# A change to a kernel

A Trainium2 kernel in raw Bass. Each change is traced through the code before it is run; then its result is given, and at the end why.

## The inputs

The reference program's inputs, by name, type and shape:

~~~text
x: float32 [4, 512, 512]
ctx_2048: float32 [4, 512, 512]
mask_BxS2_bk0: bool [4, 512]
L0_attn_q_w: float32 [512, 512]
L0_attn_q_b: float32 [512]
L0_attn_kv_w: float32 [1024, 512]
L0_attn_kv_b: float32 [1024]
L0_attn_o_w: float32 [512, 512]
L0_xattn_gamma: float32 []
L0_ffn_w_gate: float32 [2048, 512]
L0_ffn_w_up: float32 [2048, 512]
L0_ffn_w_down: float32 [512, 2048]
L1_attn_Wqkv: float32 [512, 1536]
L1_attn_bqkv: float32 [1536]
L1_attn_Wo: float32 [512, 512]
L1_attn_bo: float32 [512]
L1_ffn_gate_up_packed: int32 [2816, 64]
L1_ffn_gate_up_scales: float16 [4, 2816]
L1_ffn_down_packed: int32 [512, 176]
L1_ffn_down_scales: float16 [11, 512]
~~~

## The kernel

This version passes the check below. Parts that the changes do not touch are left out, as marked.

~~~python
from contextlib import ExitStack
import concourse.bass as bass
import numpy as np
from concourse import mybir
F32 = mybir.dt.float32
F32R = mybir.dt.float32r
BF16 = mybir.dt.bfloat16
F16 = mybir.dt.float16
I32 = mybir.dt.int32
U32 = mybir.dt.uint32
U8 = mybir.dt.uint8
U16 = mybir.dt.uint16
# ... lines 13 to 16 left out
B, S, D = 4, 512, 512
NT = S // P
NF = D // P
LOWEST = -3.0e38
LN_EPS = 1e-5
# ... lines 22 to 43 stand in the diff
    return last
def split_matmuls(pe, bank, lhs, rhs, tiles, before=None):
    steps = [(a, c, k) for a, c in PASSES for k in range(tiles)]
# ... lines 47 to 51 left out
def wait_apart(eng, past, *waits):
    eng.wait_ge(past, 1)
    for sem, value in waits:
        eng.wait_ge(sem, value)
def there(b, t):
    return 0 <= b * NT + t < B * NT
def wait_tile(eng, sem, b, t, per=1, k=None):
    if there(b, t):
        eng.wait_ge(sem, (b * NT + t) * per + (per if k is None else k))
# ... lines 61 to 68 left out
class Norm:
    def __init__(self, m, X):
        self.X = X
        self.stats = m.sbuf("stats", [P, NT, 6])
        self.mean_var = m.sbuf("mean_var", [P, NT, 2])
        self.var = m.sbuf("var_eps", [P, NT])
        self.rstd = m.sbuf("rstd", [P, NT])
        self.power = m.sbuf("power", [P, NT])
        self.power_set, self.summed, self.measured, self.averaged, self.var_ready, self.rstd_ready, self.normed = (
            m.sem(n) for n in ("power_set", "summed", "measured", "averaged", "var_ready", "rstd_ready", "normed"))
# ... lines 79 to 85 left out
    def variance(self, dve, b):
        dve.wait_ge(self.averaged, (b + 1) * NT)
        dve.tensor_scalar(self.var[:], self.mean_var[:, :, 1], LN_EPS, None, ALU.add).then_inc(self.var_ready, 1)
    def scale(self, dve, b, tiles=range(NT)):
# ... lines 90 to 96 left out
class TileNorm:
    def __init__(self, m, X):
        self.X = X
        self.stats = m.sbuf("stats", [P, NT, 6])
        self.mean_var = m.sbuf("mean_var", [P, NT, 2])
        self.var = m.sbuf("var_eps", [P, NT])
        self.rstd = m.sbuf("rstd", [P, NT])
        self.power = m.sbuf("power", [P, 1])
        self.power_set, self.summed, self.measured, self.averaged, self.var_ready, self.rstd_ready, self.normed = (
            m.sem(n) for n in ("power_set", "summed", "measured", "averaged", "var_ready", "rstd_ready", "normed"))
# ... lines 107 to 110 left out
    def statistics(self, dve, b, t):
# ... lines 112 to 119 left out
        dve.tensor_scalar(self.var[:, i:i + 1], self.mean_var[:, i, 1:2], LN_EPS, None,
                          ALU.add).then_inc(self.var_ready, 1)
    def root(self, pool, b, t):
# ... lines 123 to 125 left out
        wait_tile(pool, self.var_ready, b, t)
        pool.tensor_tensor(self.rstd[:, i:i + 1], self.var[:, i:i + 1], self.power[:], ALU.pow).then_inc(self.rstd_ready, 1)
    def scale(self, dve, b, t):
# ... lines 129 to 132 left out
        dve.tensor_scalar(self.tile(b, t), self.tile(b, t), self.mean_var[:, i, 0:1], self.rstd[:, i:i + 1],
# ... lines 134 to 143 stand in the diff
        bias_turned = m.sbuf("bias_turned", [P, NQ])
# ... lines 145 to 149 left out
        xT = m.sbuf("xT", [P, 2, NF, S], F32R)
        rot = m.sbuf("rot", [P, 2, 2, S])
        qk = m.sbuf("qk", [P, 2, S])
# ... lines 153 to 159 left out
        norm = Norm(m, X)
# ... lines 161 to 189 left out
        def freed(kind, b, i):
            return {"qk": (qk_rotated, b * NQ + i + 1), "fold": (fold_low, i + 1), "bias": (bias_kept, 1),
                    "v": (v_biased, b * NT + i + 1), "scores": (probs_ready, b * NT + i + 1),
# ... lines 193 to 199 stand in the diff
                sp.dma_start(x_raw[0][:, f], rows(xT_in[0])[:, f]).then_inc(xt_loaded[f], 16)
            for tile, source in ((bias[:], qk_bias), (bias_turned[:], qk_bias_turned), (cosT[:], cos), (sinT[:], sin),
                                 (v_column[:], v_bias)):
                sp.dma_start(tile, source).then_inc(consts, 16)
            for c in range(NF):
                sp.dma_start(columns(w_raw[1], c), columns(rows(qk_wT[1]), c)).then_inc(k_loaded[c], 16)
            sp.dma_start(v_raw, rows(v_w)).then_inc(v_loaded, 16)
            sp.dma_start(o_raw, rows(o_wT)).then_inc(o_loaded, 16)
            def x_in_place(b):
                sp.dma_start(X[:, b], rows(x_in[b])).then_inc(x_loaded[b], 16)
            sp.wait_ge(w_low, NQ)
            for f in range(NF):
                sp.dma_start(xt[:, f], rows(xT_in[1])[:, f]).then_inc(xt_loaded[f], 16)
            x_in_place(0)
            sp.wait_ge(x_low, NF)
            x_in_place(3)
            sp.wait_ge(bias_ready, 1)
            x_in_place(1)
            x_in_place(2)
            for b in range(2, B):
                sp.wait_ge(x_low, b * NF)
                for f in range(NF):
                    sp.dma_start(xt[:, f], rows(xT_in[b])[:, f]).then_inc(xt_loaded[f], 16)
        @block.gpsimd
        def _(pool):
            def add(b, o):
                pool.wait_ge(qk_rotated, b * NQ + o + 1)
                if b * NQ + o >= 2:
                    pool.wait_ge(qk_high, b * NQ + o - 1)
                    pool.wait_ge(qk_low, b * NQ + o - 1)
                if b and o < 2:
                    pool.wait_ge(v_low, b * NT)
                pool.tensor_tensor(qk[:, o % 2], rot[:, o % 2, 0], rot[:, o % 2, 1], ALU.add).then_inc(qk_summed, 1)
            def low(b, o):
                pool.wait_ge(qk_high, b * NQ + o + 1)
                pool.tensor_tensor(qkT[:, 1, o], qk[:, o % 2], qkT[:, 0, o].bitcast(F32), ALU.subtract).then_inc(qk_low, 1)
            for b in range(B):
                for o in range(NQ):
                    add(b, o)
                    if o >= 1:
                        low(b, o - 1)
                    if b and o == 5:
                        norm.root(pool, b - 1)
                low(b, NQ - 1)
            norm.root(pool, B - 1)
        @block.scalar
        def _(act):
# ... lines 247 to 298 left out
        def _(dve):
# ... lines 300 to 379 left out
        def _(pe):
# ... lines 381 to 393 left out
            def turn(b, t):
# ... lines 395 to 397 left out
                transpose_tiles(pe, banks[t], probs[:, t].rearrange("p (s n) -> p s n", s=NT), ident).then_inc(p_turned, 1)
# ... lines 399 to 413 left out
            for b in range(B):
# ... lines 415 to 433 left out
                for t in range(NT):
# ... lines 435 to 446 stand in the diff
        self.sums2 = m.sbuf("sums2", [P, 3])
        self.mean = m.sbuf("mean", [P, 3])
        self.rate = m.sbuf("rate", [P, 3])
        self.ones = m.sbuf("ones", [P, P])
        self.loaded = [m.sem(f"loaded_{n}") for n in range(12)]
        self.ones_set, self.summed, self.totals, self.spread, self.measured, self.rated, self.shifted, self.clipped, self.kept = (
            m.sem(n) for n in ("ones_set", "summed", "totals", "spread", "measured", "rated", "shifted", "clipped", "kept"))
        raw = [self.raw[n // 4][:, n % 4] for n in range(8)]
        self.chunks = raw + [raw[n] for n in (2, 3, 6, 7)]
        halves = [raw[n].bitcast(BF16)[:, h * self.CHUNK:(h + 1) * self.CHUNK] for n in (0, 1, 4, 5) for h in range(2)]
        self.homes = [self.first[:]] + halves[:7]
# ... lines 458 to 483 left out
    def keep(self, act, n, home=None):
# ... lines 485 to 491 stand in the diff
    ALL = PAIRS * TILES
# ... lines 493 to 496 left out
    SHIFT_AT = ((14, 2), (14, 7), (15, 6), (16, 2))
# ... lines 498 to 504 stand in the diff
        cH = m.sbuf("cH", [P, 2, NH, D], F32R)
# ... lines 506 to 514 left out
        gamma = m.sbuf("gamma", [P, 1])
        gamma_eye = m.sbuf("gamma_eye", [P, P])
        norm = TileNorm(m, X)
# ... lines 518 to 531 left out
        def turned_tile(n):
# ... lines 533 to 541 stand in the diff
                if g >= 2:
                    sp.wait_ge(stacked, g - 1)
                for half in range(2):
                    for h in range(NH):
                        to, at = slice(64 * half, 64 * half + 64), slice(64 * h, 64 * h + 64)
                        sp.dma_start(xd[to, g % 2, h], X[at, b, pair, :]).then_inc(loaded[g % 2], 16)
                        sp.dma_start(cd[to, g % 2, h],
                                     ctx_in[b, pair * P + 64 * h:pair * P + 64 * h + 64]).then_inc(loaded[g % 2], 16)
                if pair == 1:
                    if b >= 2:
                        sp.wait_ge(o_ready, (b - 1) * NT)
                    sp.dma_start(cT[:, b % 2], rows(ctxT_in[b])).then_inc(cT_loaded[b % 2], 16)
                if FIRST_LOAD <= g < FIRST_LOAD + 8:
                    weights.load(sp, g - FIRST_LOAD, w_ternary)
            for n in (8, 9):
                sp.wait_ge(weights.kept, n - 5)
# ... lines 558 to 563 stand in the diff
                slot = g % 2
# ... lines 565 to 582 left out
            stack(0)
            stack(1)
            for g in range(PAIRS):
# ... lines 586 to 596 stand in the diff
                    act.wait_ge(neg_ready, n + 1)
                    if n >= 4:
                        act.wait_ge(p_turned, n - 3)
                    act.activation(probs[:, n % 4], banks[n % 3][:], ACT.Exp, bias=neg[:, g % 2, k:k + 1],
                                   accum_out=total[:, g % 2, k:k + 1]).then_inc(probs_ready, 1)
                t = n - LAG
                if 0 <= t < ALL and t % TILES in BY_ACT:
                    act.wait_ge(p_turned, t + 1)
                    if t // TILES >= 2:
                        act.wait_ge(o_ready, t // TILES - 1)
                    to, source = turned_tile(t)
                    act.activation(to, source, ACT.Copy).then_inc(kept_by_act, 1)
                if k == 0 and g >= 2:
                    j = g - 2
                    act.wait_ge(spread_ready, j + 1)
                    if j >= 2:
                        act.wait_ge(scaled, j - 1)
                    act.activation(spread[:, j % 2], banks[7][:], ACT.Copy).then_inc(spread_kept, 1)
                if k in (3, 5) and FIRST_SUM <= g < FIRST_SUM + 8:
                    weights.sum(act, g - FIRST_SUM, (3, 5).index(k))
                if (g, k) in KEEP_AT:
# ... lines 618 to 623 stand in the diff
            for n in range((PAIRS - 1) * TILES + 29):
# ... lines 625 to 658 left out
                if (g, k) in CLIP_AT:
# ... lines 660 to 665 stand in the diff
                if n < ALL:
# ... lines 667 to 681 left out
                if 0 <= t < ALL:
# ... lines 683 to 685 left out
                    transpose_tiles(pe, banks[3 + t % 2], probs[:, t % 4].rearrange("p (l q) -> p l q", l=NF),
                                    ident).then_inc(p_turned, 1)
                if g >= 1 and k in (4, 6):
# ... lines 689 to 701 left out
                    if f0 == 2:
# ... lines 703 to 709 left out
                        for qq in range(NF):
                            for hh in range(NH):
                                at = slice(DH * hh, DH * hh + DH)
# ... lines 713 to 719 stand in the diff
    TILES = B * NT
    EPS = 1e-5
# ... lines 722 to 728 stand in the diff
# ... lines 729 to 747 left out
        norm = TileNorm(m, X)
# ... lines 749 to 751 left out
        had_loaded, eye_ready = m.sem("had_loaded"), m.sem("eye_ready")
# ... lines 753 to 768 left out
        for t in range(-1, TILES + 4):
# ... lines 770 to 773 left out
            if tile(t + 1):
                order.append(("qT", t + 1, 0))
# ... lines 776 to 778 left out
# ... lines 779 to 802 stand in the diff
# ... lines 803 to 851 left out
            for t in range(-1, TILES + 4):
# ... lines 853 to 858 stand in the diff
# ... lines 859 to 953 left out
            for t in range(-1, TILES + 4):
# ... lines 955 to 960 stand in the diff
# ... lines 961 to 976 left out
            def step(t):
# ... lines 978 to 1013 left out
                if tile(t - 3):
# ... lines 1015 to 1019 left out
                    for g in range(2):
                        pe.wait_ge(yT_ready, 2 * (t - 3) + g + 1)
                        for a in range(8 * g, 8 * g + 8):
                            last = pe.matmul(banks[4][:], yT[:, a], w_down[:, a], start=a == 0, stop=a == NA - 1)
                    last.then_inc(down_ready, 1)
            pe.wait_ge(had_loaded, 16)
# ... lines 1026 to 1032 stand in the diff
    SCALE = DH ** -0.5
    MASKED = -10000.0
    TILE = (3, 3, 3, 3, 2, 2, 2, 2, 1, 1, 0)
    FIRST = (0, 1, 2, 3, 0, 1, 2, 3, 0, 2, 0)
    HEADS = (1, 1, 1, 1, 1, 1, 1, 1, 2, 2, 4)
# ... lines 1038 to 1048 left out
    PARTS = ((0, 1, 0), (0, 0, 1))
# ... lines 1050 to 1056 stand in the diff
        bias = m.sbuf("bias", [P, 2 * NF])
# ... lines 1058 to 1060 left out
        mask = m.sbuf("mask", [P, P], I32)
        lowest = m.sbuf("lowest", [P, 1])
        xT = m.sbuf("xT", [P, 2, NF, S], F32R)
        v = m.sbuf("v", [P, NT, D])
        qk = m.sbuf("qk", [P, 2, 2, S], F32R)
# ... lines 1066 to 1072 left out
        count = m.sbuf("count", [P, NT * GH])
# ... lines 1074 to 1080 left out
        norm = Norm(m, X)
        flat = pT[:].rearrange("p r h t -> p (r h t)")
        bo = spread[:]
# ... lines 1084 to 1092 left out
            m.sem(n) for n in ("w_high", "w_low", "wo_loaded", "consts", "masks", "scaled_bias", "bias_ready", "bias_kept"))
# ... lines 1094 to 1100 stand in the diff
        weights_ready, counted, wholed, inverted, spread_ready, spread_kept = (
# ... lines 1102 to 1127 left out
        def tile(n):
            G, k = divmod(n, STEPS)
            i, h, heads = TILE[k], FIRST[k], HEADS[k]
            width = (i + 1) * P
            view = banks[n % 3][:, 0:heads * width].rearrange("p (h s) -> p h s", h=heads)
            return view, i, h, heads, slice(i * GH + h, i * GH + h + heads)
        def stack(eng, G, j, by):
            to, stacked = ((qS, q_stacked), (kS, k_stacked))[j]
            eng.wait_ge(qk_low, 2 * G + j + 1)
            if G >= 2 and j == 0:
                eng.wait_ge(scores_ready, (G - 1) * STEPS)
            for c, part in enumerate(PARTS[j]):
# ... lines 1140 to 1148 stand in the diff
                    stack(sp, 0, 0, 0)
                    stack(sp, 0, 1, 0)
                sp.dma_start(raw(n), piece(rows(wqkv), w, c)).then_inc(w_loaded[n], 16)
            sp.dma_start(w_o[:], rows(wo)).then_inc(wo_loaded, 16)
            for to, source in ((v_column[:], v_bias), (bo, bo_row.to_broadcast([P, D])),
                               (step_in[:], later[:, :, 0:LATER]), (own, own_head[0:LATER])):
                sp.dma_start(to, source).then_inc(consts, 16)
            for G in range(1, GROUPS):
                stack(sp, G, 0, 0)
# ... lines 1158 to 1163 stand in the diff
# ... lines 1164 to 1169 left out
            pool.tensor_copy(mask[:], wT[:, 0:P]).then_inc(masks, 1)
            stack(pool, 0, 0, 1)
# ... lines 1172 to 1177 stand in the diff
                    stack(pool, G, 0, 1)
                    stack(pool, G, 1, 1)
# ... lines 1180 to 1183 left out
                        pool.tensor_tensor(X[:, b, t, :], X[:, b, t, :], o_bias[:], ALU.add).then_inc(biased, 1)
# ... lines 1185 to 1190 stand in the diff
                act.wait_ge(x_turned, b * NF + f + 1)
                act.activation(xT[:, 0, f], banks[bank][:], ACT.Copy).then_inc(x_high, 1)
            def high(G, j):
                act.wait_ge(qk_ready, 2 * G + j + 1)
                if G:
                    for copies in (q_stacked, k_stacked)[j]:
                        act.wait_ge(copies, COPIES * G)
                act.activation(qk[:, j, 0], banks[6][:], ACT.Identity,
# ... lines 1199 to 1223 left out
            def exps(n):
                G = n // STEPS
                view, i, h, heads, columns = tile(n)
# ... lines 1227 to 1245 left out
            for n in range(GROUPS * STEPS + 10):
# ... lines 1247 to 1265 left out
                if G >= 1 and k == 0:
# ... lines 1267 to 1272 stand in the diff
                dve.tensor_tensor(xT[:, 1, f], banks[bank][:], xT[:, 0, f].bitcast(F32), ALU.subtract).then_inc(x_low, 1)
            def low(G, j):
                dve.wait_ge(qk_high, 2 * G + j + 1)
                dve.scalar_tensor_tensor(out=qk[:, j, 1], in0=banks[6][:], scalar=bias[:, j * NF + G % NF:j * NF + G % NF + 1],
                                         in1=qk[:, j, 0].bitcast(F32), op0=ALU.add, op1=ALU.subtract).then_inc(qk_low, 1)
# ... lines 1278 to 1297 left out
            def tops(n):
                G, k = divmod(n, STEPS)
                view, i, h, heads, columns = tile(n)
                own_tile = view[:, :, i * P:(i + 1) * P]
                dve.wait_ge(scores_ready, n + 1)
                if heads == 1:
                    dve.copy_predicated(own_tile[:, 0], mask[:], lowest[:, 0:1].to_broadcast([P, P])).then_inc(masked, 1)
                else:
                    dve.copy_predicated(own_tile, mask[:].unsqueeze(1).to_broadcast([P, heads, P]),
                                        lowest[:, 0:1].unsqueeze(1).to_broadcast([P, heads, P])).then_inc(masked, 1)
# ... lines 1308 to 1349 left out
            for n in range(GROUPS * STEPS + 11):
# ... lines 1351 to 1380 left out
                if 1 <= b < B:
                    if g == 1 and 7 <= k <= 10:
                        norm.statistics(dve, b - 1, k - 7)
                        if k == 10:
                            norm.variance(dve, b - 1)
# ... lines 1386 to 1392 left out
            norm.variance(dve, B - 1)
# ... lines 1394 to 1399 stand in the diff
                    pe.wait_ge(qk_low, 2 * (b * NF))
# ... lines 1401 to 1404 left out
                transpose_tiles(pe, banks[bank], X[:, b][:, :, f * P:(f + 1) * P], ident).then_inc(x_turned, 1)
# ... lines 1406 to 1440 left out
            def score(n):
                G, k = divmod(n, STEPS)
                view, i, h, heads, _ = tile(n)
# ... lines 1444 to 1521 left out
            for n in range(GROUPS * STEPS + 9):
# ... lines 1523 to 1545 left out
                if G < GROUPS:
# ... lines 1547 to 1553 left out
                    for f in range(NF):
                        if b + 1 < B and n - b * NF * STEPS == 2 * STEPS + TURN_X[f][0]:
# ... lines 1556 to 1570 stand in the diff
        self.size = m.sbuf("size", [P, self.NG, GW], U16)
        self.shift = m.sbuf("shift", [P, 1], I32)
        self.scales16 = m.sbuf("scales16", [P, self.NG * NI * 2], F16)
        self.scales = m.sbuf("scales", [P, self.NG, NI, 2])
        self.x_sorted = m.sbuf("x_sorted", [P, NT, D])
        self.loaded = [m.sem(f"loaded_{slot}") for slot in range(self.ROOM)]
        self.scales_loaded, self.scaled, self.shifts_set, self.fields, self.packed, self.unpacked, self.sorted_x = (
            m.sem(n) for n in ("scales_loaded", "scaled", "shifts_set", "fields", "packed", "unpacked", "sorted_x"))
# ... lines 1579 to 1585 left out
    def load_scales(self, sp, gu_scales):
        sp.dma_start(self.scales16[:], gu_scales).then_inc(self.scales_loaded, 16)
# ... lines 1588 to 1609 left out
# ... lines 1610 to 1616 stand in the diff
    KEYS_AT = (1, 1, 2, 2)
    VALUES_AT = (2, 2, 3, 3)
    DROP_AT = 1
# ... lines 1620 to 1626 stand in the diff
        values = m.sbuf("values", [P, 2, 2, NT, D], F32R)
        mask = m.sbuf("mask", [P, S], U8)
# ... lines 1629 to 1631 left out
        xT = m.sbuf("xT", [P, 2, 2, NF, P], F32R)
# ... lines 1633 to 1640 left out
        norm = TileNorm(m, X)
# ... lines 1642 to 1650 left out
        def tiles(bank):
            return bank[:].rearrange("p (k n) -> p k n", k=4)
# ... lines 1653 to 1661 stand in the diff
                sp.dma_start(raw_turned[:, k], rows(ctxT_in[b])[:, k]).then_inc(key_loaded[k], 16)
            def value_piece(b, k):
                sp.wait_ge(value_low, max(NT * (b - 1) + k + 1, 0))
                sp.dma_start(raw[:, k], rows(ctx_in[b])[:, k]).then_inc(value_loaded[k], 16)
            def load_mask(b):
                sp.wait_ge(drop_ready, b)
                sp.dma_start(mask[:], mask_in[b].to_broadcast([P, S])).then_inc(mask_loaded, 16)
# ... lines 1669 to 1681 left out
            for s in range(1, TILES):
# ... lines 1683 to 1690 left out
                for i in range(weights.ROOM, NI):
                    if CUT_AT[i - weights.ROOM] + 1 == s:
# ... lines 1693 to 1698 stand in the diff
                    pool.wait_ge(tops_ready, NT * (b - 1))
                    pool.wait_ge(bested, b - 1)
                pool.tensor_scalar(drop[:, b % 2], mask[:], DROPPED, -DROPPED, ALU.mult, ALU.add).then_inc(drop_ready, 1)
            def low(b, k):
                pool.wait_ge(value_high, NT * b + k + 1)
                pool.tensor_tensor(values[:, b % 2, 1, k], raw[:, k], values[:, b % 2, 0, k].bitcast(F32),
                                   ALU.subtract).then_inc(value_low, 1)
            pool.wait_ge(norm.power_set, 1)
            make_drop(0)
            for k in range(NT):
# ... lines 1709 to 1714 stand in the diff
                for piece in next_pieces(s, VALUES_AT):
# ... lines 1716 to 1721 stand in the diff
                    act.wait_ge(scores_ready, s - 1)
                act.activation(xT[:, s % 2, 0], tiles(banks[s % 2]), ACT.Copy).then_inc(x_high, 1)
            def p_highs(s):
# ... lines 1725 to 1727 left out
                act.activation(pT[:, s % 2, 0], tiles(banks[4 + s % 2]), ACT.Copy).then_inc(p_high, 1)
# ... lines 1729 to 1750 left out
            for s in range(TILES + 1):
# ... lines 1752 to 1763 left out
                if s in SORT_AT:
                    act.wait_ge(norm.normed, NT)
# ... lines 1766 to 1771 stand in the diff
                                  ALU.subtract).then_inc(x_low, 1)
            def p_lows(s):
                dve.wait_ge(p_high, s + 1)
                dve.tensor_tensor(pT[:, s % 2, 1], tiles(banks[4 + s % 2]), pT[:, s % 2, 0].bitcast(F32),
# ... lines 1776 to 1835 left out
# ... lines 1836 to 1841 stand in the diff
                transpose_tiles(pe, banks[s % 2], norm.tile(0, s).rearrange("p (k n) -> p k n", k=4), ident).then_inc(x_turned, 1)
            def turn_p(s):
# ... lines 1844 to 1846 left out
                transpose_tiles(pe, banks[4 + s % 2], probs[:, s % 2].rearrange("p (k n) -> p k n", k=4),
                                ident).then_inc(p_turned, 1)
# ... lines 1849 to 1866 left out
            for s in range(TILES + 1):
# ... lines 1868 to 1871 left out
                if s < TILES:
# ... lines 1873 to 1878 stand in the diff
        order[i] = 4 * (P * (i // 4) + np.arange(P)) + i % 4
    for i in range(8, NI):
# ... lines 1881 to 1887 stand in the diff
    STEPS = B * NI
# ... lines 1889 to 1895 stand in the diff
# ... lines 1896 to 1898 left out
        xT = m.sbuf("xT", [P, 2, NG, S], F32R)
# ... lines 1900 to 1906 left out
        norm = Norm(m, X)
# ... lines 1908 to 1922 left out
        def scale(n, g, half):
            return scales[:, g, n % NI, half:half + 1]
# ... lines 1925 to 1933 stand in the diff
                for t in range(NT):
                    sp.wait_ge(norm.normed, b * NT + t + 1)
                    sp.dma_start(rows(out[b])[:, t], X[:, b, t, :]).then_inc(stored, 16)
# ... lines 1937 to 1942 stand in the diff
# ... lines 1943 to 1947 left out
            def root(k):
                pool.wait_ge(norm.var_ready, k + 1)
                at = columns(ENDS[k])
                pool.tensor_tensor(norm.rstd[:, at], norm.var[:, at], norm.power[:, at], ALU.pow).then_inc(norm.rstd_ready, 1)
# ... lines 1952 to 1957 stand in the diff
# ... lines 1958 to 1968 left out
            for k in (B - 1, B):
# ... lines 1970 to 1975 stand in the diff
# ... lines 1976 to 1990 left out
            def x_highs(b):
                for g in range(NG):
                    act.wait_ge(x_turned, NG * b + g + 1)
                    act.activation(xT[:, 0, g], banks[4 + g][:], ACT.Copy).then_inc(x_high, 1)
# ... lines 1995 to 1997 left out
            def square(b, t):
                act.wait_ge(down_ready, NT * ((b + 1) * NI - 1) + t + 1)
# ... lines 2000 to 2005 left out
            for n in range(STEPS):
# ... lines 2007 to 2021 left out
                if i == NI - 1 and b + 1 < B:
                    x_highs(b + 1)
            high(STEPS - 1)
            for t in range(NT):
# ... lines 2026 to 2031 stand in the diff
# ... lines 2032 to 2054 left out
            def x_lows(b):
                for g in range(NG):
                    dve.wait_ge(x_high, NG * b + g + 1)
                    dve.tensor_tensor(xT[:, 1, g], banks[4 + g][:], xT[:, 0, g].bitcast(F32), ALU.subtract).then_inc(x_low, 1)
# ... lines 2059 to 2072 left out
            def mean(k):
                b, tiles = ENDS[k]
# ... lines 2075 to 2077 left out
            def add(k):
                b, tiles = ENDS[k]
# ... lines 2080 to 2083 left out
            def variance(k):
                b, tiles = ENDS[k]
# ... lines 2086 to 2088 left out
            def normalise(k):
                b, tiles = ENDS[k]
                for t in tiles:
                    dve.wait_ge(norm.rstd_ready, k + 1)
                    dve.tensor_scalar(X[:, b, t, :], X[:, b, t, :], norm.mean_var[:, t, 0:1], norm.rstd[:, t:t + 1],
                                      ALU.subtract, ALU.mult).then_inc(norm.normed, 1)
# ... lines 2095 to 2125 left out
            for k in (B - 1, B):
# ... lines 2127 to 2129 left out
                variance(k)
            for k in (B - 1, B):
# ... lines 2132 to 2137 stand in the diff
                else:
                    pe.wait_ge(up_rest, 3 * n + g)
            def turn_x(b):
                for g in range(NG):
                    if b:
                        up_emptied(b * NI - 1, g)
# ... lines 2144 to 2179 left out
            for n in range(STEPS):
# ... lines 2181 to 2194 left out
                else:
# ... lines 2196 to 2199 left out
                    if i == NI - 1 and b + 1 < B:
                        turn_x(b + 1)
                    if n > 1:
# ... lines 2203 to 2208 stand in the diff
        eye = ctx.enter_context(nc.sbuf_tensor("eye", [P, P], F32))
# ... lines 2210 to 2215 stand in the diff
                pool.memset(eye[:], 0.0).then_inc(eye_ready, 1)
                pool.wait_ge(eye_ready, 1)
# ... lines 2218 to 2240 stand in the diff
    angles = np.arange(S, dtype=np.float32)[None, :] * inv_freq.astype(np.float32)[:, None]
    cos, sin = np.cos(angles).astype(np.float32), np.sin(angles).astype(np.float32)
    return np.concatenate([cos, cos]), np.concatenate([-sin, sin])
def hadamard(n):
    h = np.ones((1, 1), np.float32)
    while h.shape[0] < n:
        h = np.block([[h, h], [h, -h]])
    return h
def causal_tables():
    later, own_head = np.zeros((P, NT - 1, P), np.float32), np.zeros((P, D), np.float32)
# ... lines 2251 to 2255 left out
def lay_out(a):
    cos, sin = (np.stack([t * np.float32(P ** -0.5), t], axis=1) for t in rope_tables())
    later, own_head = causal_tables()
    ca = np.ascontiguousarray
    qk_bias = np.concatenate([a["L0_attn_q_b"], a["L0_attn_kv_b"][:D]]).reshape(2 * NF, P)
# ... lines 2261 to 2285 left out
def kernel(**inputs):
# ... lines 2287 to 2290 left out
    ins = {name: nc.dram_tensor(f"in_{name}", a.shape, mybir.dt.from_np(a.dtype), kind="ExternalInput").ap()
# ... lines 2292 to 2296 left out
~~~

## The check

Each version is built for the chip and then run in the instruction-level simulator with its race detector on. The run must end, and the outputs must be finite and agree with the reference within bounds. A version can fail by a data race, a semaphore race, a deadlock, NaN or inf, wrong values, a read of memory that it has not written, or a refusal by the build. The simulator fills memory that was never written with NaN and refuses most reads of bytes that still belong to an earlier tile.

## Change 1, to the kernel above

~~~diff
--- before.py
+++ after.py
@@ -22,22 +22,22 @@
 ROUND = 1.5 * 2.0 ** 23
 PASSES = ((0, 0), (0, 1), (1, 0))
 class Memory:
-    def __init__(self, nc, ctx, stage):
-        self.nc, self.ctx, self.stage, self.sems = nc, ctx, stage, []
+    def __init__(self, nc, tiles, names, stage):
+        self.nc, self.tiles, self.names, self.stage, self.sems = nc, tiles, names, stage, []
     def sbuf(self, name, shape, dt=F32):
-        return self.ctx.enter_context(self.nc.sbuf_tensor(f"{self.stage}_{name}", shape, dt))
+        return self.tiles.enter_context(self.nc.sbuf_tensor(f"{self.stage}_{name}", shape, dt))
     def sem(self, name):
-        self.sems.append(self.ctx.enter_context(self.nc.semaphore(f"{self.stage}_{name}")))
+        self.sems.append(self.names.enter_context(self.nc.semaphore(f"{self.stage}_{name}")))
         return self.sems[-1]
-    def block(self):
-        self.ctx.callback(self.clear)
-        return self.ctx.enter_context(self.nc.Block())
-    def clear(self):
-        with self.nc.Block() as block:
-            @block.gpsimd
-            def _(pool):
-                for sem in self.sems:
-                    pool.sem_clear(sem)
+class Past:
+    def __init__(self, normed, names, sems):
+        self.normed, self.names, self.sems = normed, names, sems
+    def over(self, eng):
+        eng.wait_ge(self.normed, B * NT)
+    def clear(self, pool, variance):
+        pool.wait_ge(variance, 1)
+        for sem in self.sems:
+            pool.sem_clear(sem)
 def transpose_tiles(pe, bank, source, ident, tiles=4):
     for k in range(tiles):
         last = pe.transpose(bank[:, k * P:(k + 1) * P], source[:, k, :], ident)
@@ -134,10 +134,10 @@
                           ALU.subtract, ALU.mult).then_inc(self.normed, 1)
 def rows(ap):
     return ap.rearrange("(t p) n -> p t n", p=P)
-def rope_attention(nc, x_in, xT_in, qk_wT, v_w, o_wT, qk_bias, qk_bias_turned, v_bias, cos, sin, X, banks, ident):
+def rope_attention(nc, block, names, x_in, xT_in, qk_wT, v_w, o_wT, qk_bias, qk_bias_turned, v_bias, cos, sin, X, banks, ident):
     NQ = 2 * NF
     with ExitStack() as ctx:
-        m = Memory(nc, ctx, "rope")
+        m = Memory(nc, ctx, names, "rope")
         wT = m.sbuf("wT", [P, 2, NF, 2, D], F32R)
         fold = m.sbuf("fold", [P, 2, NF, D], F32R)
         bias = m.sbuf("bias", [P, NQ])
@@ -193,7 +193,6 @@
                     "out": (norm.summed, b * NT + i + 1)}[kind]
         def columns(tile, c):
             return tile[:, :, c * P:(c + 1) * P]
-        block = m.block()
         @block.sync
         def _(sp):
             for f in range(NF):
@@ -435,12 +434,13 @@
                     pe.wait_ge(p_low, b * NT + t + 1)
                     split_matmuls(pe, take("out", b, t), lambda a, k: pT[:, a, t, k * P:(k + 1) * P],
                                   lambda a, k: v[:, a, k], NT).then_inc(out_ready, 1)
+        return Past(norm.normed, names, m.sems)
 class TernaryWeights:
     FF = 4 * D
     CHUNK = FF
     EPS = 1e-5
-    def __init__(self, nc, ctx):
-        m = self.m = Memory(nc, ctx, "weights")
+    def __init__(self, nc, ctx, names):
+        m = self.m = Memory(nc, ctx, names, "weights")
         self.raw = [m.sbuf(f"raw{w}", [P, 4, self.CHUNK]) for w in range(2)]
         self.first = m.sbuf("first", [P, self.CHUNK], BF16)
         self.sums = m.sbuf("sums", [P, 3, 8])
@@ -485,7 +485,7 @@
         act.wait_ge(self.clipped, n + 1)
         act.wait_ge(self.kept, n)
         act.activation(self.homes[n] if home is None else home, self.chunks[n], ACT.Copy, bias=-ROUND).then_inc(self.kept, 1)
-def head_attention(nc, ctx_in, ctxT_in, gamma_in, w_ternary, weights, X, banks, ident):
+def head_attention(nc, block, names, past, ctx_in, ctxT_in, gamma_in, w_ternary, weights, X, banks, ident):
     DH, NH = 64, 2
     TILES = NH * NF
     PAIRS = B * NT
@@ -498,7 +498,7 @@
     CLIP_AT = ((14, 6), (15, 2), (15, 7), (16, 6))
     KEEP_AT = ((15, 5), (16, 1), (16, 3), (16, 6))
     with ExitStack() as ctx:
-        m = Memory(nc, ctx, "heads")
+        m = Memory(nc, ctx, names, "heads")
         xd = m.sbuf("xd", [P, 2, NH, D])
         cd = m.sbuf("cd", [P, 2, NH, D])
         xS = m.sbuf("xS", [P, 2, NH, D], F32R)
@@ -533,9 +533,9 @@
             g, k = divmod(n, TILES)
             h, q = divmod(k, NF)
             return (pT[:, g % 2, h, :, q * P:(q + 1) * P], banks[3 + n % 2][:].rearrange("p (l q) -> p l q", l=NF))
-        block = m.block()
         @block.sync
         def _(sp):
+            past.over(sp)
             sp.dma_start(gamma[:], gamma_in.to_broadcast([P, 1])).then_inc(gamma_loaded, 16)
             for g in range(PAIRS):
                 b, pair = divmod(g, NT)
@@ -558,6 +558,7 @@
                 weights.load(sp, n, w_ternary)
         @block.gpsimd
         def _(pool):
+            past.over(pool)
             pool.memset(weights.ones[:], 1.0).then_inc(weights.ones_set, 1)
             pool.wait_ge(norm.power_set, 1)
             def stack(g):
@@ -586,11 +587,14 @@
                 if g + 2 < PAIRS:
                     stack(g + 2)
                 add(g)
+                if g == 1:
+                    past.clear(pool, norm.var_ready)
                 if g >= 1:
                     norm.root(pool, 0, g - 1)
             norm.root(pool, 0, PAIRS - 1)
         @block.scalar
         def _(act):
+            past.over(act)
             for n in range(ALL + TILES + 1):
                 g, k = divmod(n, TILES)
                 if n < ALL:
@@ -618,6 +622,7 @@
                     weights.keep(act, KEEP_AT.index((g, k)))
         @block.vector
         def _(dve):
+            past.over(dve)
             norm.constants(dve)
             dve.wait_ge(gamma_loaded, 16)
             dve.tensor_scalar(gamma_eye[:], ident, gamma[:, 0:1], None, ALU.mult).then_inc(gamma_ready, 1)
@@ -660,6 +665,7 @@
                     weights.clip(dve, CLIP_AT.index((g, k)))
         @block.tensor
         def _(pe):
+            past.over(pe)
             for n in range(ALL + TILES):
                 g, k = divmod(n, TILES)
                 h, q = divmod(k, NF)
@@ -713,7 +719,8 @@
                                 one = inverse[:, j % 2, hh * NF + qq:hh * NF + qq + 1].to_broadcast([P, DH])
                                 last = pe.matmul(banks[7][at, qq * P:(qq + 1) * P], one, gamma_eye[:], start=True, stop=True)
                         last.then_inc(spread_ready, 1)
-def ternary_ffn(nc, w_ternary, weights, hadamard, X, banks, ident):
+        return Past(norm.normed, names, m.sems)
+def ternary_ffn(nc, block, names, past, w_ternary, weights, hadamard, X, banks, ident):
     FF = 4 * D
     NA = FF // P
     CH = FF // D
@@ -722,7 +729,7 @@
     QB = 128.0
     NORMAL = float(np.float32(1.0 / np.sqrt(FF)))
     with ExitStack() as ctx:
-        m = Memory(nc, ctx, "ternary")
+        m = Memory(nc, ctx, names, "ternary")
         w_down = m.sbuf("w_down", [P, NA, D], BF16)
         had = m.sbuf("had", [P, P])
         eye16 = m.sbuf("eye16", [P, P], BF16)
@@ -779,24 +786,28 @@
         def emptied(kind, t, i):
             return {"yT": (yT_ready, 2 * t + i + 1), "zT": (zT_ready, CH * t + i + 1), "y": (y_kept, CH * t + i + 1),
                     "qT": (qT_ready, t + 1)}[kind]
-        block = m.block()
         @block.sync
         def _(sp):
+            past.over(sp)
             sp.dma_start(had[:], hadamard).then_inc(had_loaded, 16)
             for n in (10, 11):
                 sp.wait_ge(weights.kept, n - 3)
                 weights.load(sp, n, w_ternary)
         @block.gpsimd
         def _(pool):
+            past.over(pool)
             for t in range(TILES + 4):
                 if tile(t):
                     pool.wait_ge(z_ready, CH * (t + 1))
                     if t >= 2:
                         pool.wait_ge(butterfly, 3 * (t - 1))
                     butterflies(pool, z[:, t % 2], z1[:, t % 2], 1).then_inc(first_done, 1)
+                if t == 3:
+                    past.clear(pool, norm.var_ready)
                 norm.root(pool, 0, t - 3)
         @block.scalar
         def _(act):
+            past.over(act)
             SUM_AT = ((0, 2), (0, 3), (1, 0), (1, 1), (1, 2), (1, 3), (2, 0), (2, 1))
             def silus(t, c):
                 if not tile(t):
@@ -853,6 +864,7 @@
                 step(t)
         @block.vector
         def _(dve):
+            past.over(dve)
             norm.constants(dve)
             dve.tensor_copy(eye16[:], ident).then_inc(eye_ready, 1)
             def quantized(t):
@@ -955,6 +967,7 @@
                 step(t)
         @block.tensor
         def _(pe):
+            past.over(pe)
             def take(*use):
                 n = place[use]
                 if n >= 3:
@@ -1026,7 +1039,8 @@
             pe.wait_ge(eye_ready, 1)
             for t in range(-1, TILES + 4):
                 step(t)
-def causal_attention(nc, wqkv, qk_bias, v_bias, wo, bo_row, later, own_head, X, banks, ident):
+        return Past(norm.normed, names, m.sems)
+def causal_attention(nc, block, names, past, gpsimd_copies, wqkv, qk_bias, v_bias, wo, bo_row, later, own_head, X, banks, ident):
     DH, GH = 32, 4
     GROUPS = B * NF
     STEPS = 11
@@ -1050,7 +1064,7 @@
     COPIES = 16 * 3 * GH // 2
     LATER = (NT - 1) * GH
     with ExitStack() as ctx:
-        m = Memory(nc, ctx, "causal")
+        m = Memory(nc, ctx, names, "causal")
         wH = m.sbuf("wH", [P, NF, 3 * D], F32R)
         wL = m.sbuf("wL", [P, NF, 3 * D], F32R)
         w_o = m.sbuf("w_o", [P, NF, D])
@@ -1094,7 +1108,7 @@
         x_turned, x_high, x_low, biased = (m.sem(n) for n in ("x_turned", "x_high", "x_low", "biased"))
         qk_ready, qk_high, qk_low, v_ready, v_kept, sums_ready, tails_kept = (
             m.sem(n) for n in ("qk_ready", "qk_high", "qk_low", "v_ready", "v_kept", "sums_ready", "tails_kept"))
-        q_stacked, k_stacked = ([m.sem(f"{x}_stacked_{by}") for by in ("sync", "gpsimd")] for x in "qk")
+        q_stacked, k_stacked = ([m.sem(f"{x}_stacked_by_sync"), by_gpsimd] for x, by_gpsimd in zip("qk", gpsimd_copies))
         scores_ready, masked, tops_ready, neg_ready, probs_ready, p_turned, kept_by_act, kept_by_dve = (
             m.sem(n) for n in ("scores_ready", "masked", "tops_ready", "neg_ready", "probs_ready", "p_turned",
                                "kept_by_act", "kept_by_dve"))
@@ -1140,9 +1154,9 @@
                 for h in (2 * by, 2 * by + 1):
                     eng.dma_start(to[DH * c:DH * c + DH, G % 2, h].bitcast(F32),
                                   qk[DH * h:DH * h + DH, j, part].bitcast(F32)).then_inc(stacked[by], 16)
-        block = m.block()
         @block.sync
         def _(sp):
+            past.over(sp)
             sp.dma_start(bias[:], qk_bias).then_inc(bias_loaded, 16)
             for n, (w, c) in enumerate(pieces):
                 if n == 4:
@@ -1158,6 +1172,7 @@
                 stack(sp, G, 1, 0)
         @block.gpsimd
         def _(pool):
+            past.over(pool)
             pool.memset(lowest[:], MASKED).then_inc(masks, 1)
             for i in range(NT):
                 pool.memset(count[:, i * GH:(i + 1) * GH], float(P * (NT - 1 - i))).then_inc(masks, 1)
@@ -1172,6 +1187,8 @@
             stack(pool, 0, 1, 1)
             for G in range(1, GROUPS + 1):
                 b, g = divmod(G, NF)
+                if G == NF + 3:
+                    past.clear(pool, norm.var_ready)
                 if b and g == 3:
                     norm.root(pool, b - 1)
                 if G < GROUPS:
@@ -1185,6 +1202,7 @@
             norm.root(pool, B - 1)
         @block.scalar
         def _(act):
+            past.over(act)
             act.wait_ge(bias_loaded, 16)
             act.activation(extra[:, 0:1], bias[:, 0:1], ACT.Exp).then_inc(warmed, 1)
             def x_highs(b, f, bank):
@@ -1267,6 +1285,7 @@
                     own_weights(G - 1)
         @block.vector
         def _(dve):
+            past.over(dve)
             norm.constants(dve)
             def x_lows(b, f, bank):
                 dve.wait_ge(x_high, b * NF + f + 1)
@@ -1394,6 +1413,7 @@
             norm.scale(dve, B - 1)
         @block.tensor
         def _(pe):
+            past.over(pe)
             w = (wH, wL)
             def turn_x(b, f, bank):
                 if b:
@@ -1556,15 +1576,16 @@
                             turn_x(b + 1, f, TURN_X[f][1])
             for t in range(NT):
                 output(B - 1, t, 6 + t % 2)
+        return Past(norm.normed, names, m.sems)
 GU = 1408
 NI = GU // P
 class Fp4Weights:
     UNPACK = 2.0 ** 14
     NG = 4
     ROOM = 3
-    def __init__(self, nc, ctx):
+    def __init__(self, nc, ctx, names):
         GW = 2 * P
-        m = self.m = Memory(nc, ctx, "fp4_weights")
+        m = self.m = Memory(nc, ctx, names, "fp4_weights")
         self.values = m.sbuf("values", [P, self.NG, NI, GW], F32R)
         self.raw = m.sbuf("raw", [P, self.NG, self.ROOM, GW], U16)
         self.bits = m.sbuf("bits", [P, 2, self.NG, GW], U16)
@@ -1610,7 +1631,7 @@
     def sort(self, act, b, t, X):
         act.activation(self.x_sorted[:, t].rearrange("p (g n j) -> p g n j", g=self.NG, n=4),
                        X[:, b, t, :].rearrange("p (g j n) -> p g n j", g=self.NG, n=4), ACT.Copy).then_inc(self.sorted_x, 1)
-def memory_attention(nc, ctx_in, ctxT_in, mask_in, weights, fp4_in, X, banks, ident):
+def memory_attention(nc, block, names, past, ctx_in, ctxT_in, mask_in, weights, fp4_in, X, banks, ident):
     SCALE = D ** -0.5
     DROPPED = 2.0 ** 105
     TILES = B * NT
@@ -1620,7 +1641,7 @@
     CUT_AT = (3, 4, 6, 7, 8, 10, 11, 12, 13, 14, 15)
     SORT_AT = (8, 9, 10, 11)
     with ExitStack() as stack:
-        m = Memory(nc, stack, "memory")
+        m = Memory(nc, stack, names, "memory")
         raw_turned = m.sbuf("raw_turned", [P, NF, S])
         raw = m.sbuf("raw", [P, NT, D])
         keys = m.sbuf("keys", [P, 2, 2, NF, S], F32R)
@@ -1653,9 +1674,9 @@
         def next_pieces(s, at):
             b, t = divmod(s, NT)
             return [(b + 1, k) for k in range(NT) if at[k] == t and b + 1 < B]
-        block = m.block()
         @block.sync
         def _(sp):
+            past.over(sp)
             gu_packed, gu_scales = fp4_in
             def key_piece(b, k):
                 sp.wait_ge(key_low, max(NF * (b - 1) + k + 1, 0))
@@ -1693,6 +1714,7 @@
                         weights.load(sp, i, gu_packed)
         @block.gpsimd
         def _(pool):
+            past.over(pool)
             def make_drop(b):
                 pool.wait_ge(mask_loaded, 16 * (b + 1))
                 if b >= 2:
@@ -1709,6 +1731,8 @@
                 low(0, k)
             for s in range(TILES + 2):
                 b, t = divmod(s, NT)
+                if s == 2:
+                    past.clear(pool, norm.var_ready)
                 norm.root(pool, 0, s - 2)
                 if t == DROP_AT and b + 1 < B:
                     make_drop(b + 1)
@@ -1716,6 +1740,7 @@
                     low(*piece)
         @block.scalar
         def _(act):
+            past.over(act)
             def x_highs(s):
                 act.wait_ge(x_turned, s + 1)
                 if s >= 2:
@@ -1766,6 +1791,7 @@
                     weights.sort(act, 0, SORT_AT.index(s), X)
         @block.vector
         def _(dve):
+            past.over(dve)
             def x_lows(s):
                 dve.wait_ge(x_high, s + 1)
                 dve.tensor_tensor(xT[:, s % 2, 1], tiles(banks[s % 2]), xT[:, s % 2, 0].bitcast(F32),
@@ -1836,6 +1862,7 @@
             norm.scale(dve, 0, TILES - 1)
         @block.tensor
         def _(pe):
+            past.over(pe)
             def turn_x(s):
                 if s >= 2:
                     pe.wait_ge(x_low, s - 1)
@@ -1873,6 +1900,7 @@
                     turn_p(s)
                 if s + 2 < TILES:
                     turn_x(s + 2)
+        return Past(norm.normed, names, m.sems)
 def hidden_order():
     order = np.empty((NI, P), np.int64)
     for i in range(8):
@@ -1881,7 +1909,7 @@
         order[i, :96] = 4 * (2 * P + np.arange(96)) + i - 8
         order[i, 96:] = 4 * (2 * P + 32 * (i - 8) + np.arange(32)) + 3
     return order
-def fp4_ffn(nc, weights, d_packed, d_scales, out, X, banks, ident):
+def fp4_ffn(nc, block, names, past, weights, d_packed, d_scales, out, X, banks, ident):
     UNPACK = 2.0 ** 14
     RMS_EPS = 1e-6
     NG = 4
@@ -1889,7 +1917,7 @@
     SLOTS = 3
     ENDS = [(b, range(NT)) for b in range(B - 1)] + [(B - 1, range(0, 2)), (B - 1, range(2, NT))]
     with ExitStack() as stack:
-        m = Memory(nc, stack, "fp4")
+        m = Memory(nc, stack, names, "fp4")
         wd = m.sbuf("wd", [P, 2, NI, D], F32R)
         d_raw = m.sbuf("d_raw", [P, 5, D], U16)
         d_scale = m.sbuf("d_scale", [P, 5, D], F16)
@@ -1925,9 +1953,9 @@
         def columns(end):
             b, tiles = end
             return slice(tiles.start, tiles.stop)
-        block = m.block()
         @block.sync
         def _(sp):
+            past.over(sp)
             sp.dma_start(d_raw[:], d_packed).then_inc(d_loaded, 16)
             sp.dma_start(d_scale[:], d_scales.to_broadcast([4, 32, 5, D])).then_inc(ds_loaded, 16)
             for b in range(B):
@@ -1937,6 +1965,7 @@
             sp.wait_ge(stored, 16 * B * NT)
         @block.gpsimd
         def _(pool):
+            past.over(pool)
             def low(n):
                 pool.wait_ge(h_high, n + 1)
                 pool.tensor_tensor(hT[:, n % SLOTS, 1], up[:, n % 2], hT[:, n % SLOTS, 0].bitcast(F32),
@@ -1952,6 +1981,8 @@
             pool.wait_ge(norm.power_set, 1)
             for n in range(STEPS):
                 b, i = divmod(n, NI)
+                if n == NI + 5:
+                    past.clear(pool, norm.var_ready)
                 if b and i == 5:
                     root(b - 1)
                 pool.wait_ge(gate_odd, 2 * n + 2)
@@ -1970,6 +2001,7 @@
                 root(k)
         @block.scalar
         def _(act):
+            past.over(act)
             def even(n, g):
                 if n >= 2:
                     act.wait_ge(h_ready, n - 1)
@@ -2026,6 +2058,7 @@
                 square(B - 1, t)
         @block.vector
         def _(dve):
+            past.over(dve)
             norm.constants(dve)
             def d_cut(i):
                 slot, parts = source(i)
@@ -2132,6 +2165,7 @@
                 normalise(k)
         @block.tensor
         def _(pe):
+            past.over(pe)
             def up_emptied(n, g):
                 if g == 0:
                     pe.wait_ge(up_first, n + 1)
@@ -2203,6 +2237,7 @@
                         down(n - 2, range(2, NT))
             down(STEPS - 2, range(NT))
             down(STEPS - 1, range(NT))
+        return Past(norm.normed, names, m.sems)
 def decoder_kernel(nc, ins, out):
     with ExitStack() as ctx:
         X = ctx.enter_context(nc.sbuf_tensor("X", [P, B, NT, D], F32))
@@ -2210,6 +2245,7 @@
         banks = [ctx.enter_context(nc.psum_tensor(f"bank{n}", [P, 512], F32)) for n in range(8)]
         ident = eye[:]
         eye_ready = ctx.enter_context(nc.semaphore("eye_ready"))
+        gpsimd_copies = [ctx.enter_context(nc.semaphore(f"{x}_stacked_by_gpsimd")) for x in "qk"]
         with nc.Block() as block:
             @block.gpsimd
             def _(pool):
@@ -2218,23 +2254,39 @@
                 pool.affine_select(out=eye[:], in_=eye[:], compare_op=ALU.not_equal, fill=1.0, base=0,
                                    pattern=[[-1, P]], channel_multiplier=1).then_inc(eye_ready, 1)
                 pool.wait_ge(eye_ready, 2)
-        i = ins
-        rope_attention(nc, i["x"], i["xT"], (i["q_wT"], i["k_wT"]), i["v_w"], i["o_wT"],
-                       i["qk_bias"], i["qk_bias_turned"], i["v_bias"], i["cos"], i["sin"], X, banks, ident)
-        with ExitStack() as shared:
-            weights = TernaryWeights(nc, shared)
-            shared.callback(weights.m.clear)
-            w_ternary = (i["w_gate"], i["w_up"], i["w_down"])
-            head_attention(nc, i["ctx"], i["ctxT"], i["gamma"], w_ternary, weights, X, banks, ident)
-            ternary_ffn(nc, w_ternary, weights, i["hadamard"], X, banks, ident)
-        causal_attention(nc, i["wqkv"], i["causal_bias"], i["causal_v_bias"], i["wo"], i["bo"], i["later"],
-                         i["own_head"], X, banks, ident)
-        with ExitStack() as shared:
-            weights = Fp4Weights(nc, shared)
-            shared.callback(weights.m.clear)
-            fp4_in = (i["gu_packed"], i["gu_scales"])
-            memory_attention(nc, i["ctx"], i["ctxT"], i["mask"], weights, fp4_in, X, banks, ident)
-            fp4_ffn(nc, weights, i["d_packed"], i["d_scales"], out, X, banks, ident)
+            @block.tensor
+            def _(pe):
+                pe.wait_ge(eye_ready, 2)
+            def names():
+                return ctx.enter_context(ExitStack())
+            i = ins
+            rope = rope_attention(nc, block, names(), i["x"], i["xT"], (i["q_wT"], i["k_wT"]), i["v_w"], i["o_wT"],
+                                  i["qk_bias"], i["qk_bias_turned"], i["v_bias"], i["cos"], i["sin"], X, banks, ident)
+            with ExitStack() as shared:
+                weight_names = names()
+                weights = TernaryWeights(nc, shared, weight_names)
+                w_ternary = (i["w_gate"], i["w_up"], i["w_down"])
+                heads = head_attention(nc, block, names(), rope, i["ctx"], i["ctxT"], i["gamma"], w_ternary, weights, X, banks, ident)
+                rope.names.close()
+                ternary = ternary_ffn(nc, block, names(), heads, w_ternary, weights, i["hadamard"], X, banks, ident)
+                heads.names.close()
+            ternary.sems += weights.m.sems
+            causal = causal_attention(nc, block, names(), ternary, gpsimd_copies, i["wqkv"], i["causal_bias"], i["causal_v_bias"], i["wo"], i["bo"],
+                                      i["later"], i["own_head"], X, banks, ident)
+            ternary.names.close()
+            weight_names.close()
+            with ExitStack() as shared:
+                weights = Fp4Weights(nc, shared, names())
+                fp4_in = (i["gu_packed"], i["gu_scales"])
+                memory = memory_attention(nc, block, names(), causal, i["ctx"], i["ctxT"], i["mask"], weights, fp4_in, X, banks, ident)
+                causal.names.close()
+                fp4 = fp4_ffn(nc, block, names(), memory, weights, i["d_packed"], i["d_scales"], out, X, banks, ident)
+                memory.names.close()
+        with nc.Block() as block:
+            @block.gpsimd
+            def _(pool):
+                for sem in [eye_ready] + gpsimd_copies + weights.m.sems + fp4.sems:
+                    pool.sem_clear(sem)
 def rope_tables():
     half = P // 2
     inv_freq = (np.float32(1.0) / np.float32(10000.0) ** (np.arange(half, dtype=np.float32) / np.float32(half)))
~~~

### Trace

1. Hunks in order.
- `Memory`: tiles and semaphores get separate stacks; `block()` and `clear()` go. New `Past`: `over` waits `normed >= B * NT` = 16; `clear` waits a variance semaphore >= 1, then runs `sem_clear` on `sems`.
- `rope_attention`: uses the caller's `block`, returns `Past(norm.normed, names, m.sems)`.
- `TernaryWeights`, `Fp4Weights`: take `names`.
- `head_attention`, `ternary_ffn`, `causal_attention`, `memory_attention`, `fp4_ffn`: `past.over` opens all five engines; `past.clear(pool, norm.var_ready)` stands at `g == 1`, `t == 3`, `G == NF + 3`, `s == 2`, `n == NI + 5`.
- `causal_attention`: `q_stacked[1]` and `k_stacked[1]` become the kernel-wide `gpsimd_copies`.
- `decoder_kernel`: one block for `eye` and six stages; `pe.wait_ge(eye_ready, 2)`; name stacks close one stage late; a last block clears the rest.
No shape, bank index or compute operand changes.

2. Removed blocks. Gone are the boundary after the `eye` block, five boundaries between stages, and the clearing blocks. In their place stand one PE wait and 25 waits on `normed`. SBUF tiles are opened and closed in the same order as before, so there is no space sum to form.

3. Does `normed` reach 16? `TileNorm.scale` ends in `.then_inc(self.normed, 1)` per tile, and heads, ternary and memory run 16 tiles: 16. `Norm.scale` has its body left out; it takes `tiles=range(NT)`, and fp4's consumers count this semaphore as `b * NT + t + 1`, which is 16 at b = 3, t = 3. In the printed lines DVE alone increments it, so a wait for 16 has one set of increments.

4. Who writes `eye` before its first read? Pool: `memset`, then `affine_select(...).then_inc(eye_ready, 1)`, value 2. PE waits for 2 ahead of rope's `transpose_tiles(pe, banks[t], ..., ident)`. DVE reads `ident` in heads (`gamma_eye`) and ternary (`eye16`) after `past.over(dve)`; rope's `normed` follows `out_ready`, a PE increment behind that wait. The chain holds. Rope's ACT and DVE bodies are left out.

5. Is the old stage finished at `normed == 16`, so that its SBUF bytes and banks can be reused? One engine at a time.
- Pool: rope ends with `norm.root(pool, B - 1)`, heads with `norm.root(pool, 0, PAIRS - 1)`, ternary at t = 18 with tile 15 (t = 19 is tile 16, outside `there`), causal with `norm.root(pool, B - 1)`, memory at s = 17 with tile 15. Each root increments `rstd_ready` and writes the `rstd` that the last scale reads.
- PE: the last matmuls (`out_ready`, `down_ready`, `output(B - 1, t, ...)`) feed the last tile. The Trainium skill, "PSUM — Partial Sum Buffer", states that matmuls start and complete in program order.
- ACT in heads: the loop ends at n = 136, g = 17, k = 0, j = 15, the copy of `banks[7]` with `spread_kept`; it belongs to pair 15 and lies upstream of that pair's scale.
- DVE: causal ends with `norm.scale(dve, B - 1)`, memory with `norm.scale(dve, 0, TILES - 1)`. The DVE tails of rope, heads and ternary are left out.
The tails listed in this step all sit upstream of the sixteenth increment.

6. Work that crosses a boundary. In heads, SP ends with `weights.load(sp, n, ...)` for n = 8, 9 after `weights.kept >= 3, 4`; these may be in flight when ternary starts. They land in `weights.chunks`, tiles of `shared`, which stays open through ternary, and they increment `weights.loaded[n]`, which is not in `heads.sems`. `weights.keep` at (16, 6) also writes a shared home and counts `kept`. In memory, `weights.load` and `weights.sort` write `Fp4Weights` tiles and count on `loaded` and `sorted_x`, alive until the final block. Nothing in flight touches a freed tile or a cleared semaphore.

7. Can a clear hang? Heads: g = 1 is followed by `norm.root(pool, 0, 0)`, whose `wait_tile` asks `var_ready >= 1`. Ternary t = 3 and memory s = 2 precede the same root of tile 0. Causal: G = 7 gives b = 1, g = 3, then `norm.root(pool, 0)`. Fp4: n = 16 gives b = 1, i = 5, then `root(0)` with `wait_ge(norm.var_ready, 1)`. In each case the added wait sits directly before the root that needs the same value, so no new cycle arises.

8. Can the clear of the old `normed` overtake an engine's `past.over`? `var_ready >= 1` comes from DVE after the first output tile, which passed through PE and ACT. SP is the engine to test; its wait is its first line. Heads: the `xd`/`cd` loads follow it and feed pair 0. Ternary: `had` follows it, and `pe.wait_ge(had_loaded, 16)` precedes every `step(t)`. Causal: `act.wait_ge(bias_loaded, 16)`. Memory: key and value pieces of batch 0. Fp4: `d_raw` feeds `wd` for the first down product. All five engines have passed the wait. Their older waits, such as SP's `x_low` waits in rope, come earlier in the same streams.

9. Late increments against the clear. An old semaphore with no final waiter, possibly `warmed` or `masked`, was incremented by an instruction ahead of that engine's `past.over`, a whole first tile of the next stage earlier. The Trainium skill, "PSUM — Partial Sum Buffer", calls the ScalarE, VectorE and GpSimdE queues strict FIFO; that is an order of the queue, and the waits on these semaphores are left out. The chain in step 8 runs through later completions of the same engines.

10. Reuse of semaphore numbers. `rope.names.close()` comes after heads is built, so ternary may take rope's numbers; they were cleared at heads g = 1, before Pool's roots for tiles 0 to 15, hence before heads' `normed == 16`, which every ternary engine awaits. Causal may take heads' numbers, cleared at ternary t = 3. `Fp4Weights` and memory may take ternary's and the ternary weights' numbers: `ternary.sems += weights.m.sems` runs before causal is built, and the clear at G = 7 precedes `norm.root(pool, B - 1)`. Fp4 may take causal's, cleared at s = 2. Each number is zero before first use, as the Trainium skill, "DMA: Bandwidth & Descriptors", requires of a DMA semaphore.

11. `gpsimd_copies`. Only causal uses them: `stack(pool, G, j, 1)` adds 3 parts × 2 heads × 16 = 96 per group, equal to `COPIES = 16 * 3 * GH // 2` = 96. They start at zero and are cleared in the last block.

12. End. SP waits `stored >= 256`; the last block clears `eye_ready`, `gpsimd_copies`, the fp4 weights' and fp4's semaphores. Memory's were cleared at n = 16. At most two stages and one weights set hold semaphores at once; the lists are partly left out, so the total cannot be formed.

13. Weighing. No printed line gives a certain fault. Possible ones, in order: a clear unordered with a stray increment (step 9), a tail instruction in omitted DVE or ACT code outside the `normed` chain (step 5), a refusal over semaphore count or repeated engine bodies in one block. The riskiest new access is `pool.sem_clear` of the old `normed` against SP's `past.over`; `pool.wait_ge(variance, 1)` closes it. The version is expected to pass.

Verdict before the run: it passes the check (chance of passing: 60 in 100).

### Result

The version passed the check. It also gave the right result on a Trainium2 chip.

## Why change 1 passed

A near version failed with a semaphore race:

~~~text
SemaphoreRace: Pool (I-22219) drains, which waits for semaphore $128  to reach 1536, the software DGE's count for the DMAs it queued on it, but the semaphore is at 0 after being decremented or cleared without a dma_reset: on hardware Pool is still waiting (dma_reset the semaphore before clearing it).
~~~

From that version to this one:

~~~diff
--- before.py
+++ after.py
@@ -1041,5 +1041,5 @@
                 step(t)
         return Past(norm.normed, names, m.sems)
-def causal_attention(nc, block, names, past, wqkv, qk_bias, v_bias, wo, bo_row, later, own_head, X, banks, ident):
+def causal_attention(nc, block, names, past, gpsimd_copies, wqkv, qk_bias, v_bias, wo, bo_row, later, own_head, X, banks, ident):
     DH, GH = 32, 4
     GROUPS = B * NF
@@ -1109,5 +1109,5 @@
         qk_ready, qk_high, qk_low, v_ready, v_kept, sums_ready, tails_kept = (
             m.sem(n) for n in ("qk_ready", "qk_high", "qk_low", "v_ready", "v_kept", "sums_ready", "tails_kept"))
-        q_stacked, k_stacked = ([m.sem(f"{x}_stacked_{by}") for by in ("sync", "gpsimd")] for x in "qk")
+        q_stacked, k_stacked = ([m.sem(f"{x}_stacked_by_sync"), by_gpsimd] for x, by_gpsimd in zip("qk", gpsimd_copies))
         scores_ready, masked, tops_ready, neg_ready, probs_ready, p_turned, kept_by_act, kept_by_dve = (
             m.sem(n) for n in ("scores_ready", "masked", "tops_ready", "neg_ready", "probs_ready", "p_turned",
@@ -2246,4 +2246,5 @@
         ident = eye[:]
         eye_ready = ctx.enter_context(nc.semaphore("eye_ready"))
+        gpsimd_copies = [ctx.enter_context(nc.semaphore(f"{x}_stacked_by_gpsimd")) for x in "qk"]
         with nc.Block() as block:
             @block.gpsimd
@@ -2271,5 +2272,5 @@
                 heads.names.close()
             ternary.sems += weights.m.sems
-            causal = causal_attention(nc, block, names(), ternary, i["wqkv"], i["causal_bias"], i["causal_v_bias"], i["wo"], i["bo"],
+            causal = causal_attention(nc, block, names(), ternary, gpsimd_copies, i["wqkv"], i["causal_bias"], i["causal_v_bias"], i["wo"], i["bo"],
                                       i["later"], i["own_head"], X, banks, ident)
             ternary.names.close()
@@ -2285,6 +2286,5 @@
             @block.gpsimd
             def _(pool):
-                pool.sem_clear(eye_ready)
-                for sem in weights.m.sems + fp4.sems:
+                for sem in [eye_ready] + gpsimd_copies + weights.m.sems + fp4.sems:
                     pool.sem_clear(sem)
 def rope_tables():
~~~

The change clears the `m.sems` of the first five stages mid-block with `pool.sem_clear`, inside `Past.clear`; those of `fp4_ffn` wait for the last block. That holds for semaphores raised by compute engines or by SP's DMAs. It breaks for a semaphore on which Pool queued DMAs.

`stack(pool, G, j, 1)` issues such DMAs with `.then_inc(stacked[by], 16)`: 3 parts × 2 heads × 16 = 96 per group, and 16 groups give 1536, the count in the message. In the near version these two semaphores came from `m.sem`, so they stood in causal's `m.sems`, and `past.clear` at `s == 2` of `memory_attention` zeroed them. Pool's drain (I-22219, likely at the end of the long block) then waited for 1536 on `$128`, likely one of the two, and found 0.

The rule comes from the message: Pool's drain waits for the software DGE's count on such a semaphore, so a clear without `dma_reset` before that drain leaves Pool waiting.

The deciding line is `q_stacked, k_stacked = ([m.sem(f"{x}_stacked_by_sync"), by_gpsimd] ...)`: `gpsimd_copies` stay outside `m.sems` and are cleared in the last `nc.Block()`, after the long block ends. The original kernel was protected the same way: `Memory.clear` ran in its own block after the stage's block had closed.

The trace in hindsight. The trace forecast the pass without the deciding cause. Step 11 counted 96 = `COPIES` and noted that `gpsimd_copies` are cleared in the last block, but never asked why they left `m.sems`. Step 13 named the clear of `normed` against SP's wait as the riskiest access; the near run shows a different one. Steps 7, 8 and 10 closed real risks. Steps 3, 4, 5, 9 and 12 rested partly on left-out lines. The run settles these doubts for the checker: stray increments, omitted tails, the semaphore total and repeated engine bodies in one block. The chip run gave the right result too.

To carry over. When semaphore clears move from a separate block into the middle of a shared block, list the semaphores that GpSimd-issued DMAs increment, and check that none is cleared before Pool's drain without a `dma_reset`.
